# A change to a kernel

A Trainium2 kernel in raw Bass. Each change is traced through the code before it is run; then its result is given, and at the end why.

## The inputs

The reference program's inputs, by name, type and shape:

~~~text
x: float32 [4096, 256]
src: int32 [65536]
dst: int32 [65536]
edge_attr_16: float32 [65536, 16]
edge_weight: float32 [65536]
L0_gnn_vn_emb0: float32 [256]
L0_gnn_We: float32 [5, 16, 256]
L0_gnn_be: float32 [5, 256]
L0_gnn_W1: float32 [5, 256, 512]
L0_gnn_b1: float32 [5, 512]
L0_gnn_W2: float32 [5, 512, 256]
L0_gnn_b2: float32 [5, 256]
L0_gnn_bn_g: float32 [5, 256]
L0_gnn_bn_b: float32 [5, 256]
L0_gnn_bn_m: float32 [5, 256]
L0_gnn_bn_v: float32 [5, 256]
L0_gnn_Wv1: float32 [4, 256, 256]
L0_gnn_bv1: float32 [4, 256]
L0_gnn_vn_g: float32 [4, 256]
L0_gnn_vn_b: float32 [4, 256]
L0_gnn_vn_m: float32 [4, 256]
L0_gnn_vn_v: float32 [4, 256]
L0_gnn_Wv2: float32 [4, 256, 256]
L0_gnn_bv2: float32 [4, 256]
L1_gnn_W_rel: float32 [256, 256]
L1_gnn_b_rel: float32 [256]
L1_gnn_W_root: float32 [256, 256]
L1_gnn_gamma: float32 [256]
L1_gnn_beta: float32 [256]
L2_gnn_W: float32 [256, 256]
L2_gnn_att_src: float32 [8, 32]
L2_gnn_att_dst: float32 [8, 32]
L2_gnn_bias: float32 [256]
L3_gnn_W1: float32 [256, 256]
L3_gnn_b1: float32 [256]
L3_gnn_W2: float32 [256, 256]
L3_gnn_b2: float32 [256]
L3_gnn_W3: float32 [256, 256]
L3_gnn_b3: float32 [256]
~~~

## The kernel

This version passes the check below. Parts that the changes do not touch are left out, as marked.

~~~python
import numpy as np
import concourse.bass as bass
from concourse import mybir
from contextlib import ExitStack
F32 = mybir.dt.float32
I32 = mybir.dt.int32
ALU = mybir.AluOpType
ACT = mybir.ActivationFunctionType
AX = mybir.AxisListType
P = 128
N = 4096
D = 256
# ... lines 13 to 16 left out
HEADS = 8
C = D // HEADS
NB = N // P
# ... lines 20 to 28 left out
GW = D + HEADS
AW = D + HEADS + 1
RW = AW + 3
# ... lines 32 to 35 left out
def build(nc, x, src, dst, edge_attr, edge_weight, vn_emb0, We, be, W1, b1, W2, b2, bn_g, bn_b, bn_m, bn_v,
# ... lines 37 to 39 left out
    with ctx:
# ... lines 41 to 48 left out
        att_table = nc.dram_tensor("att_table", [N, GW], F32, kind="Internal").ap()
        rows_table = nc.dram_tensor("rows_table", [NO * P, U * RW], F32, kind="Internal").ap()
        stack_table = nc.dram_tensor("stack_table", [NO * P, U * P], BF16, kind="Internal").ap()
        H = sb("H", [P, NB * D])
        AGG = sb("AGG", [P, NB * AW])
        Y = sb("Y", [P, NB * D])
# ... lines 55 to 74 left out
        wa_sb = sb("wa_sb", [P, 2, D])
        wb_sb = sb("wb_sb", [P, 2, D])
        b1_col = sb("b1_col", [P, 4])
        rows = sb("rows", [P, 5, D])
# ... lines 79 to 82 left out
        vn = sb("vn", [P, D])
# ... lines 84 to 87 left out
        tab = sb("tab", [P, 2, GW])
# ... lines 89 to 97 left out
        dinv = sb("dinv", [P, NB])
        shared = sb("shared", [P, 12 * D])
        taken = [0]
        def share(cols):
# ... lines 102 to 108 stand in the diff
        stk_f = stk[:, :, :].rearrange("p o n -> p (o n)").bitcast(F32)
        GTp, DTp = stk_f[:, 0:2 * P], stk_f[:, 2 * P:5 * P]
        S_of = (S, stk_f[:, 0:U * P].rearrange("p (u e) -> p u e", u=U),
                w1_sb[:, :, :].rearrange("p a (b e) -> p (a b) e", e=P),
# ... lines 113 to 117 left out
        picks = share(MT * (HEADS + 1)).rearrange("p (t h) -> p t h", t=MT)
        al, cand = (share(U * HEADS).rearrange("p (u h) -> p u h", u=U) for n in range(2))
# ... lines 120 to 158 left out
        o_used = sem("o_used")
        tab_ready = sem("tab_ready")
        stored = [sem("stored0"), sem("stored1")]
# ... lines 162 to 174 left out
        targets_ready, shift_made, decay_ready = sem("targets_ready"), sem("shift_made"), sem("decay_ready")
# ... lines 176 to 191 left out
        def flat(ap):
            return ap.rearrange("p a b -> p (a b)")
        def copied(o, i):
            return nc.vector.tensor_scalar(o, i, 1.0, None, ALU.mult)
# ... lines 196 to 211 left out
        def one_hots(dve, h, blk, c, g):
            dve.wait_ge(onehot_used, c + 4 * g + 4)
            nc.vector.scalar_tensor_tensor(
                S[:, 4 * g:4 * g + 4, :], iota[:, :].unsqueeze(1).to_broadcast([P, 4, P]),
                block_start[:, bass.ds(blk, 1)],
                dst_f[:, bass.ds(U * h + 4 * g, 4)].unsqueeze(2).to_broadcast([P, 4, P]), ALU.add, ALU.is_equal
# ... lines 218 to 220 left out
        def next_indices(act, k, i, ob, scores=None):
            for q in range(U * ob, U * ob + U):
                act.wait_ge(gathered[q], 16 * (NG * k + i + 1))
            if scores:
                scores(i, ob)
            nc.scalar.copy(idx[:, U * ob:U * ob + U],
# ... lines 227 to 230 left out
        def gather_octet(pool, k, i, ob, table, gw, behind=0):
# ... lines 232 to 234 left out
            for q in range(U * ob, U * ob + U):
                nc.gpsimd.indirect_dma_start(
                    ring[:, q, 0:gw], None, table,
                    bass.IndirectOffsetOnAxis(ap=idx[:, q:q + 1], axis=0)).then_inc(gathered[q], 16)
        def gather_rows(pool, k, table, gw, behind=0):
            if k == 0:
                gather_octet(pool, 0, 0, OB - 1, table, gw)
            with pool.Fori(1 if k == 0 else 0, NG) as i:
                for ob in range(OB):
                    gather_octet(pool, k, i, ob, table, gw, behind)
        def edge_pass(kind, k, loads=None, first_work=None, first_dve=None, side=None):
            with nc.Block() as block:
# ... lines 247 to 254 left out
                def _(pe):
                    if first_work:
                        first_work[0](pe)
                    with pe.Fori(0, NG) as i:
                        for ob in range(OB):
                            h = OB * i + ob
                            cnt = pe.value_load(span_row[0:1, bass.ds(2 * h + 1, 1)], min_val=1, max_val=NB)
                            def unit(_, first):
                                c = pe.snap(npe)
                                pe.wait_ge(unit_added, c + 2 * U)
                                for u in range(U):
                                    q = U * ob + u
                                    if first:
# ... lines 268 to 332 left out
        def message_pass(l, loads, loads_behind, first_work, w2, own_loads, next_be):
# ... lines 334 to 339 left out
            with nc.Block() as block:
# ... lines 341 to 439 left out
                def _(act):
                    nc.scalar.copy(whole(AGG, D, AW), whole(Hc)).then_inc(sums_start, 1)
# ... lines 442 to 453 left out
                    def copy(n):
                        act.wait_ge(f_turned, n + 1)
                        nc.scalar.copy(tT[:, 0, :], psT[:, 0:D]).then_inc(f_copied, 1)
                    def move(n, b1, b2):
# ... lines 458 to 461 left out
                        else:
                            act.dma_start(tab[:, 0, 0:D], x[bass.ds(b1 * P, P), :]).then_inc(f_stored, 16)
# ... lines 464 to 519 left out
                def _(dve):
# ... lines 521 to 536 left out
                    def put_in(n, b):
                        dve.wait_ge(f_turned, n)
                        copied(tin[:, 0, :], block_of(AGG, b, AW)).then_inc(f_in, 1)
                    def normalise(b):
# ... lines 541 to 548 left out
                        copied(tab[:, 1, 0:D], hn).then_inc(n_tab, 1)
                        dve.drain()
                        dve.reg_add(nn_dve, nn_dve, 1)
                    def finish(n, b, before):
# ... lines 553 to 555 left out
                        if next_be is not None:
# ... lines 557 to 559 left out
                            nc.vector.tensor_tensor(tab[:, 0, 0:D], hn, next_be[:, :], ALU.add).then_inc(f_tab, 1)
                            nc.vector.tensor_tensor(hn, hn, vn[:, :], ALU.add)
                        else:
# ... lines 563 to 565 left out
                            nc.vector.tensor_tensor(hn, hn, tab[:, 0, 0:D], ALU.add).then_inc(f_tab, 1)
# ... lines 567 to 630 left out
        def conv_pass(n, k, bias, w, loads=None):
# ... lines 632 to 636 left out
            with nc.Block() as block:
# ... lines 638 to 698 left out
                def _(act):
                    nc.scalar.copy(whole(AGG, D, AW), whole(Y)).then_inc(sums_start, 1)
                    act.reg_mov(done_act[0], 0)
                    act.reg_mov(done_act[1], 0)
                    def copy(m):
                        if final:
                            act.wait_ge(f_in, m)
                            nc.scalar.activation(rstd[:, 0:1], mv[:, 0, 1:2],
                                                 ACT.Sqrt, bias=eps[:, 0:1]).then_inc(f_copied, 1)
                        else:
                            act.wait_ge(f_turned, m + 1)
                            nc.scalar.activation(tT[:, 0, :], psT[:, 0:D], ACT.Relu).then_inc(f_copied, 1)
# ... lines 711 to 736 left out
                def _(dve):
# ... lines 738 to 763 left out
                    def finish(m, b):
                        if final:
# ... lines 766 to 769 left out
                            nc.vector.tensor_scalar(tab[:, 0, 0:D], block_of(AGG, b, AW),
                                                    mv[:, 0, 0:1], rstd[:, 0:1],
                                                    ALU.subtract, ALU.mult).then_inc(f_tab, 1)
                        else:
# ... lines 774 to 778 left out
                            copied(tab[:, 0, 0:D], block_of(Y, b)).then_inc(f_tab, 1)
# ... lines 780 to 819 left out
        def attention_pass(k, loads):
# ... lines 821 to 835 left out
            shift_now, shift_new, decay = vn[:, :], be_in[:, :], be_row[:, :]
            am, ad = flat(a_max[:, :, :]), flat(a_dst[:, :, :])
# ... lines 838 to 865 left out
            with nc.Block() as block:
# ... lines 867 to 886 left out
                def _(sp):
                    def store(i, ob):
# ... lines 889 to 910 left out
                def _(pe):
# ... lines 912 to 950 left out
                    def find(b, c):
                        for g in range(2):
                            pe.wait_ge(a_copied, c + U + 4 * g + 4)
                            for u in range(4 * g, 4 * g + 4):
                                ins = nc.tensor.matmul(psO[:, W * u:W * (u + 1)], ST[:, P * u:P * u + P],
                                                       flat(tgt[:, :, :])[:, bass.ds(b * W, W)],
# ... lines 957 to 978 left out
                    def step(i, ob, picking):
                        h = OB * i + ob
                        n = 2 * (i + 1) + ob
                        def sums(c, first, u0, u1):
                            bank = sums_bank(pe, c)
                            for u in range(u0, u1):
                                if first:
                                    if u % 4 == 0:
                                        pe.wait_ge(weighed, U * h + u + 4)
                                elif u % 4 == 0:
                                    pe.wait_ge(b_made, pe.snap(nx_pe) + u + 4)
                                ins = nc.tensor.matmul(bank, S_att[ob if first else OB][:, u, :],
                                                       ring[:, AR + U * (ob % 2) + u, 0:AW],
                                                       start=(u == 0), stop=(u == U - 1))
                                if u % 4 == 3:
                                    ins.then_inc(b_used, 4)
# ... lines 995 to 998 left out
                        sums(c, True, 0, U - 2)
# ... lines 1000 to 1002 left out
                        sums(c, True, U - 2, U)
# ... lines 1004 to 1007 left out
                        with pe.If(cnt > 1):
                            with pe.Fori(1, cnt):
                                c = pe.snap(nb_pe)
                                pe.wait_ge(b_added, c + U)
                                sums(c, False, 0, U)
# ... lines 1013 to 1032 left out
                def _(act):
# ... lines 1034 to 1036 left out
                    def scores(i, ob):
# ... lines 1038 to 1041 left out
                        nc.scalar.copy(gs[:, U * HEADS * ob:U * HEADS * (ob + 1)].rearrange("p (u h) -> p u h", u=U),
                                       gather_slots(ob)[:, :, D:GW]).then_inc(scores_in, 1)
                        nc.scalar.copy(idx[:, U * ob:U * ob + U],
# ... lines 1045 to 1048 left out
                    def hots(h, half):
                        lo, cnt = span_of(act, h)
                        def unit(b, first):
                            c = act.snap(nm_act)
                            q = half if first else 2
                            if first:
# ... lines 1055 to 1069 left out
                    def look_up(i, ob):
                        h = OB * i + ob
                        cnt = act.value_load(span_row[0:1, bass.ds(2 * h + 1, 1)], min_val=1, max_val=NB)
                        def unit(_, first):
                            c = act.snap(na_act)
                            for g in range(2):
                                act.wait_ge(a_turned, c + U + 4 * g + 4)
                                act.wait_ge(a_found, c + 4 * g + 4)
                                nc.scalar.copy(ST[:, 512 * g:512 * g + 512], turnedS[g]).then_inc(a_copied, 4)
                            act.reg_add(na_act, na_act, U)
                        units(act, None, cnt, unit)
                    def exp(i, ob):
                        act.wait_ge(logits, OB * i + ob + 1)
                        nc.scalar.activation(row_slots(ob)[:, :, D:GW], al[:, :, :], ACT.Exp).then_inc(exps, 1)
                    def exp_decay(i):
                        act.wait_ge(shift_made, i + 1)
                        nc.scalar.activation(decay, decay, ACT.Exp).then_inc(decay_ready, 1)
                    def step(i, ob, picking):
                        n = 2 * (i + 1) + ob
                        if not isinstance(i, int):
                            if ob < 2:
                                scores(step_on(i, 1), ob + 2)
                            else:
                                with act.If(i < NG - 2):
                                    scores(step_on(i, 2), ob - 2)
# ... lines 1095 to 1102 left out
                    scores(0, 0)
                    scores(0, 1)
                    hots(0, 0)
                    hots(1, 1)
                    scores(0, 2)
                    scores(0, 3)
# ... lines 1109 to 1112 left out
                    scores(1, 0)
                    exp(0, 0)
                    look_up(0, 1)
                    scores(1, 1)
# ... lines 1117 to 1120 left out
                        step(NG - 1, ob, False)
                @block.vector
                def _(dve):
                    nc.vector.memset(zeros, 0.0).then_inc(zeros_ready, 1)
# ... lines 1125 to 1132 stand in the diff
                    dve.reg_mov(nb_dve, 0)
                    dve.reg_mov(nm_dve, 0)
                    dve.drain()
                    uns = dve.value_load(unsorted_i[0:1, 0:1], min_val=0, max_val=1)
                    def number(n):
# ... lines 1138 to 1140 left out
                        copied(d16[:, :].rearrange("p (q h) -> p q h", h=HEADS),
                               dst_f[:, bass.ds(MT * at_n, MT)].unsqueeze(2).to_broadcast([P, MT, HEADS])
                               ).then_inc(d16_ready, 1)
                    def scan(n):
# ... lines 1145 to 1148 left out
                        with dve.If(uns > 0):
# ... lines 1150 to 1152 left out
                            with dve.Fori(1, P) as s:
                                nc.vector.tensor_tensor(pen[:, :], DT, DTp[:, bass.ds(P - s, P)], ALU.is_equal)
                                dve.drain()
                                nc.vector.tensor_scalar(pen[:, :], pen[:, :], 1.0, BIG, ALU.subtract, ALU.mult)
# ... lines 1157 to 1163 left out
                                nc.vector.tensor_tensor(last[:, :], last[:, :], pen[:, :], ALU.mult)
                                dve.drain()
                        with dve.Else():
# ... lines 1167 to 1169 left out
                            nc.vector.tensor_scalar(pen[:, :], pen[:, :], -BIG, None, ALU.mult)
# ... lines 1171 to 1173 left out
                        nc.vector.tensor_tensor(run[:, :], run[:, :], last[:, :], ALU.mult).then_inc(runs_ready, 1)
                        number(n + 1)
                    def split_picks(n):
# ... lines 1177 to 1180 left out
                        nc.vector.tensor_scalar(picks_b[:, :, PW - 1:PW],
                                                lastT.rearrange("p (t h) -> p t h", h=HEADS)[:, :, 0:1],
                                                FLAG, None, ALU.mult)
                        dve.drain()
                        nc.vector.tensor_tensor(rest_f, runs, part[0], ALU.subtract)
# ... lines 1186 to 1188 left out
                        nc.vector.tensor_tensor(part[2], rest_f, part[1], ALU.subtract).then_inc(picks_ready, 1)
                    def merge(h):
                        lo, cnt = span_of(dve, h)
                        def unit(b, first):
# ... lines 1193 to 1198 left out
                            nc.vector.scalar_tensor_tensor(
                                cand[:, :, :], pv[:, :, PW - 1:PW].to_broadcast([P, U, HEADS]), FLAG,
                                cand[:, :, :], ALU.subtract, ALU.add).then_inc(picks_read, 1)
# ... lines 1202 to 1205 left out
                            a = am[:, bass.ds(b * HEADS, HEADS)]
# ... lines 1207 to 1210 left out
                    def split_into(col, t):
                        tmp = heads(shift_new)
                        parts = [tgt[:, :, W2 * s + col:W2 * s + col + HEADS] for s in range(3)]
                        nc.vector.tensor_copy(parts[0], t)
                        dve.drain()
                        nc.vector.tensor_tensor(tmp, t, parts[0], ALU.subtract)
                        dve.drain()
# ... lines 1218 to 1234 stand in the diff
                    def rescale(i):
                        lo, _ = span_of(dve, OB * i)
                        lo3, cnt3 = span_of(dve, OB * i + OB - 1)
                        count = dve.snap(nc.s_assert_within(lo3 + cnt3 - lo, 1, NB,
                                                            skip_runtime_bounds_check_because="spans follow"))
                        dve.wait_ge(decay_ready, i + 1)
                        def unit(b, first):
                            f = decay[:, bass.ds(b * HEADS, HEADS)]
                            a = AGG[:, bass.ds(b * AW, D)].rearrange("p (h c) -> p h c", h=HEADS)
                            nc.vector.tensor_tensor(a, a, f.unsqueeze(2).to_broadcast([P, HEADS, C]), ALU.mult)
                            a = AGG[:, bass.ds(b * AW + D, HEADS)]
                            nc.vector.tensor_tensor(a, a, f, ALU.mult)
                        units(dve, lo, count, unit)
                        dve.drain()
                    def add_sums():
# ... lines 1250 to 1252 left out
                        a = AGG[:, bass.ds(in_range(dve.snap(last_blk)) * AW, AW)]
                        nc.vector.tensor_tensor(a, a, sums_bank(dve, c + U), ALU.add).then_inc(b_added, U)
                    def look_up(ob, h, b, first):
                        c = dve.snap(na_dve)
                        for g in range(2):
                            if first:
# ... lines 1259 to 1272 left out
                    def exponents(i, ob):
# ... lines 1274 to 1279 left out
                        nc.vector.tensor_tensor(al[:, :, :], row_slots(ob)[:, :, D:GW], found[:, :, 0:HEADS], ALU.add)
                        dve.drain()
                        nc.vector.scalar_tensor_tensor(al[:, :, :], al[:, :, :], 0.2, al[:, :, :],
                                                       ALU.mult, ALU.max)
                        dve.drain()
                        nc.vector.tensor_tensor(al[:, :, :], al[:, :, :], found[:, :, HEADS:2 * HEADS],
                                                ALU.subtract).then_inc(logits, 1)
                    def step(i, ob, picking):
# ... lines 1288 to 1290 left out
                        for g in range(2):
                            r = row_slots(ob)[:, 4 * g:4 * g + 4, :]
                            hv = r[:, :, 0:D].rearrange("p u (h c) -> p u h c", h=HEADS)
                            nc.vector.tensor_tensor(
                                hv, hv, r[:, :, D:GW].unsqueeze(3).to_broadcast([P, 4, HEADS, C]),
                                ALU.mult).then_inc(weighed, 4)
                        add_sums()
                        if ob == 0:
                            dve.drain()
                            rescale(i)
                        if picking:
# ... lines 1302 to 1308 stand in the diff
                        ahead(i, ob, 1, exponents)
                        if picking:
                            merge(2 * n)
                        cnt = dve.snap(cnt_dve[ob])
# ... lines 1313 to 1324 left out
                            again(1, True)
                            with dve.If(cnt > 2):
                                with dve.Fori(2, cnt) as j:
                                    again(j, False)
# ... lines 1329 to 1334 stand in the diff
                    for n in range(2):
                        scan(n)
# ... lines 1337 to 1343 stand in the diff
                    exponents(0, 0)
                    look_up_first(0, 1)
                    look_up_rest(0, 1)
                    with dve.Fori(0, NG - 1) as i:
# ... lines 1348 to 1352 left out
        def staged(eng, *stages):
            ramp = max(2, (len(stages) + 1) // 2 * 2)
            for b in range(ramp):
                for s, stage in enumerate(stages):
                    if b >= s:
                        stage(b - s, (b - s) % 2, (b - s) // 2)
            with eng.Fori(ramp // 2, NB // 2) as j:
                for q in range(2):
                    for s, stage in enumerate(stages):
                        stage(2 * j + (q - s), (q - s) % 2, j + (q - s) // 2)
            for b in range(NB, NB + ramp):
                for s, stage in enumerate(stages):
                    if b - s < NB:
                        stage(b - s, (b - s) % 2, (b - s) // 2)
# ... lines 1367 to 1373 stand in the diff
            def free(b):
                return NB * m + b + 1
            def rest(b, q, hb):
                pass
            with nc.Block() as block:
# ... lines 1379 to 1385 stand in the diff
                        for q in range(2):
                            sp.wait_ge(stored[q], 16 * ((NB // 2) * (st + 1) + 1))
                        sp.sem_inc(loads_seen, 1)
                @block.gpsimd
                def _(pool):
                    def add(b, q, hb):
                        pool.wait_ge(o_used, ready(b))
                        pool.wait_ge(stored[q], 16 * ((NB // 2) * st + hb + 1))
                        pool_post(pool, b, q).then_inc(tab_ready, 1)
                    if pool_post:
                        staged(pool, add)
                @block.vector
                def _(dve):
                    def before(b, q, hb):
                        dve.wait_ge(t_done, free(b))
# ... lines 1401 to 1408 stand in the diff
                def _(pe):
                    def turn(b, q, hb):
                        pe.wait_ge(t_in, ready(b))
# ... lines 1412 to 1416 left out
                    def result(b, q, hb):
                        pe.wait_ge(t_copied, ready(b))
                        pe.wait_ge(o_used, free(b))
                        for f in range(2):
                            ins = nc.tensor.matmul(result_of(q, width), tT[:, q, P * f:P * f + P],
                                                   weights[:, f, 0:width], start=(f == 0), stop=(f == 1))
                        ins.then_inc(o_done, 1)
                    def add_rows(b, q, hb):
                        pe.wait_ge(o_used, ready(b))
# ... lines 1426 to 1428 left out
                    staged(pe, turn, result, *([rest, add_rows] if sum_rows else []))
                @block.scalar
                def _(act):
                    def copy(b, q, hb):
# ... lines 1433 to 1445 stand in the diff
                def _(dve):
                    for step in steps:
                        step()
                        dve.drain()
        def on_scalar(steps):
            with nc.Block() as block:
                @block.scalar
                def _(act):
                    for step in steps:
                        step()
                        act.drain()
        def on_tensor(steps):
            with nc.Block() as block:
                @block.tensor
                def _(pe):
                    for step in steps:
# ... lines 1462 to 1469 stand in the diff
            with nc.Block() as block:
                @block.sync
                def _(sp):
# ... lines 1473 to 1475 left out
        def copy_in(sp, s, count, *copies):
            for o, i in copies:
                sp.dma_start(o, i).then_inc(s, 16)
            count[0] += 16 * len(copies)
            sp.wait_ge(s, count[0])
# ... lines 1481 to 1483 left out
        scratch = flat(w1_sb[:, :, :])
        iota_t = scratch[:, 0:P].bitcast(I32)
        start_t = scratch[:, P:P + NB].bitcast(I32)
        with nc.Block() as block:
            @block.sync
            def _(sp):
# ... lines 1490 to 1493 left out
                sp.dma_start(AGG[:, 0:NO * P].rearrange("p (h v) -> p h v", v=P),
# ... lines 1495 to 1501 left out
            def _(pe):
# ... lines 1503 to 1512 left out
                pe.sem_inc(stored[0], 16)
                pe.sem_inc(stored[1], 16)
                for s in (t_in, t_done, t_copied, o_done, o_used):
# ... lines 1516 to 1525 left out
            def _(act):
                act.reg_mov(nf_act, 1)
                act.dma_start(vn[:, :], row_bcast(vn_emb0)).then_inc(first_rows, 16)
                act.dma_start(be_row[:, :], row_bcast(be[0])).then_inc(first_rows, 16)
                for c in range(4):
                    act.dma_start(whole(H)[:, 8 * c:8 * c + 8, :],
                                  x.rearrange("(b p) f -> p b f", p=P)[:, 8 * c:8 * c + 8, :]).then_inc(x_in[c], 16)
            @block.vector
            def _(dve):
# ... lines 1535 to 1543 left out
                nc.vector.memset(ring[:, :, AW - 1:RW], 1.0)
# ... lines 1545 to 1547 left out
        pairs_t = flat(w2_odd[:, :, :])
        on_vector([
# ... lines 1550 to 1561 left out
        on_vector([
# ... lines 1563 to 1580 left out
        on_vector([
# ... lines 1582 to 1591 left out
            lambda: nc.vector.tensor_scalar(mixed, last_of, -1.0, NB - 1.0, ALU.mult, ALU.add),
            lambda: nc.vector.scalar_tensor_tensor(last_of, mixed, flag, last_of, ALU.mult, ALU.add),
            lambda: nc.vector.scalar_tensor_tensor(mixed, first_of, flag, first_of, ALU.mult, ALU.subtract),
            lambda: nc.vector.tensor_tensor(last_of, last_of, mixed, ALU.add),
            lambda: nc.vector.tensor_scalar_add(last_of, last_of, 1.0),
            lambda: nc.vector.scalar_tensor_tensor(mixed, last_of, float(NB), mixed, ALU.mult, ALU.subtract),
            lambda: nc.vector.tensor_copy(span_pairs[:, :, 0:1], mixed.unsqueeze(2)),
            lambda: nc.vector.tensor_copy(span_pairs[:, :, 1:2], last_of.unsqueeze(2)),
# ... lines 1600 to 1605 left out
        on_vector([
# ... lines 1607 to 1620 left out
        def of_octet(part, h, copies):
            return part[:, P * (h % 2):P * (h % 2) + P].rearrange("p (u f) -> p u f", u=U).unsqueeze(2).to_broadcast(
# ... lines 1623 to 1667 left out
        with nc.Block() as block:
# ... lines 1669 to 1674 left out
            def _(dve):
# ... lines 1676 to 1685 left out
                for hp in range(NO // 2):
# ... lines 1687 to 1689 left out
                    hb, mb, lb = parts_of(hp)
# ... lines 1691 to 1720 left out
            def _(act):
                def high_part(h):
# ... lines 1723 to 1725 left out
                    nc.scalar.copy(stacked(h, 0, 3), of_octet(parts_of(h // 2)[0], h, 3)).then_inc(stk_high, 1)
                act.wait_ge(src_in, 16)
                nc.scalar.copy(idx[:, :], src_i[:, 0:RING]).then_inc(idx_ready, OB)
                high_part(0)
                for h in range(NO):
# ... lines 1731 to 1735 left out
                    nc.scalar.copy(stk[:, h % OB, :], turned_b[h % 2]).then_inc(stk_copied, 1)
# ... lines 1737 to 1757 left out
        def layer(l, last_layer):
# ... lines 1759 to 1796 left out
            def first_dve(dve):
# ... lines 1798 to 1826 left out
                nc.vector.tensor_tensor(vtin, psV[:, 0:D], vn[:, :], ALU.add).then_inc(vn_dve, 1)
                dve.wait_ge(vn_pe, VPE * l + 2)
                nc.vector.tensor_scalar(vtT, psT[:, 0:D], 1.0, None, ALU.mult).then_inc(vn_dve, 1)
# ... lines 1830 to 1834 left out
                nc.vector.tensor_scalar(vtT, psT[:, 0:D], 1.0, None, ALU.mult).then_inc(vn_dve, 1)
# ... lines 1836 to 1855 left out
        def layer_norm(store=None, t=AGG, pitch=AW):
# ... lines 1857 to 1898 left out
        def on_both(*steps, stats_too=False):
            cut = 21
            with nc.Block() as block:
                @block.vector
                def _(dve):
                    for step in steps:
                        step(nc.vector, 0, cut)
                        dve.drain()
                    if stats_too:
                        for b in range(cut):
                            block_stats(b)
                        dve.wait_ge(pool_rows, both_count[0] + 1)
                        for b in range(cut, NB):
                            block_stats(b)
                @block.gpsimd
                def _(pool):
                    for step in steps:
                        step(nc.gpsimd, cut, NB)
                        pool.drain()
                    pool.sem_inc(pool_rows, 1)
            both_count[0] += 1
        pool_rows = sem("pool_rows")
        both_count = [0]
        H, Y = Y, H
        def col_w(w):
            return w.rearrange("(f p) n -> p f n", p=P)
        wg = hT[:, :, 0:GW + HEADS]
# ... lines 1926 to 1930 left out
        def second_loads(sp):
# ... lines 1932 to 1934 left out
            for o, i in ((rows[:, 0, :], row_bcast(gamma)), (rows[:, 1, :], row_bcast(beta)),
                         (rows[:, 2, :], row_bcast(gat_bias)), (hT[:, :, 0:D], col_w(gat_W)),
# ... lines 1937 to 1951 left out
        def copy_weights(dve):
            dve.wait_ge(weights_in, 16 * 3)
            dve.wait_ge(weights_turned, 1)
            for s_ in range(2):
                for f in range(2):
                    ins = nc.vector.tensor_copy((wa_sb, wb_sb)[s_][:, f, :], turned_weight(s_, f))
# ... lines 1958 to 1961 left out
        def root_start(act):
            for t in (root_copied, root_done, root_used):
                act.sem_inc(t, 1)
            nc.scalar.copy(flat(tin[:, :, :]), H[:, 0:2 * D]).then_inc(root_in, 1)
# ... lines 1966 to 1983 left out
        def root_act(act, i, ob):
            if ob == 1:
                act.wait_ge(root_turned, i + 1)
                act.wait_ge(root_done, i + 1)
                nc.scalar.copy(flat(tT[:, :, :]), psT[:, 0:2 * D]).then_inc(root_copied, 1)
            if ob == 3:
                nc.scalar.copy(flat(tin[:, :, :]), pair(H, i + 1)).then_inc(root_in, 1)
        def root_dve(dve, i, ob):
            if ob == 3:
                dve.wait_ge(root_done, i + 2)
                nc.vector.tensor_tensor(pair(Y, i).rearrange("p (b f) -> p b f", f=D),
                                        psO[:, 0:2 * D].rearrange("p (b f) -> p b f", f=D),
                                        over(bias_row[:, :], 2), ALU.add).then_inc(root_used, 1)
# ... lines 1997 to 1999 left out
        def pre_second(dve, b, q):
            return copied(tin[:, q, :], blk(AGG, b, D, AW))
        def to_agg(dve, b, q):
            return nc.vector.tensor_tensor(blk(AGG, b, D, AW), result_of(q), blk(Y, b), ALU.add)
        node_phase(0, pre_second, to_agg, sum_rows=lambda b: blk(AGG, b, D, AW))
        squares_pool, squares_dve, squared = sem("squares_pool"), sem("squares_dve"), sem("squared")
        def rows_of(t, b0, b1, pitch=D):
            return whole(t, D, pitch)[:, b0:b1, :]
        def sums(b0, b1):
            return rows_of(AGG, b0, b1, AW)
        on_vector([lambda: nc.vector.tensor_scalar(scale_row[:, :], psA[:, 0:D], 1.0 / N, None, ALU.mult)])
# ... lines 2011 to 2013 left out
        with nc.Block() as block:
            @block.vector
            def _(dve):
                for g in dve_groups:
                    r = sums(GRP * g, GRP * g + GRP)
                    nc.vector.tensor_tensor(r, r, over(scale_row[:, :], GRP), ALU.subtract).then_inc(squares_dve, 1)
                prod = tin2[:, :, :]
                for r, scores in ((0, D), (1, D + HEADS)):
                    nc.vector.tensor_tensor(prod, hT[:, :, 0:D], att_rows[:, r:r + 1, :].to_broadcast([P, 2, D]),
                                            ALU.mult)
                    dve.drain()
                    for f in range(2):
                        nc.vector.tensor_reduce(hT[:, f, scores:scores + HEADS],
# ... lines 2027 to 2029 left out
            def _(pool):
                for g in pool_groups:
                    r = sums(GRP * g, GRP * g + GRP)
                    nc.gpsimd.tensor_tensor(r, r, over(scale_row[:, :], GRP), ALU.subtract).then_inc(squares_pool, 1)
            @block.scalar
            def _(act):
                for g in range(NB // GRP):
# ... lines 2037 to 2040 left out
                    nc.scalar.activation(rows_of(Y, GRP * g, GRP * g + GRP), sums(GRP * g, GRP * g + GRP), ACT.Square
                                         ).then_inc(squared, 1)
            @block.tensor
            def _(pe):
                for b in range(NB):
                    if b % GRP == 0:
                        pe.wait_ge(squared, b // GRP + 1)
                    nc.tensor.matmul(psV[:, 0:D], ones[:, :], Y[:, D * b:D * b + D],
                                     start=(b == 0), stop=(b == NB - 1))
        on_scalar([lambda: nc.scalar.activation(scale_row[:, :], psV[:, 0:D], ACT.Sqrt, bias=eps[:, 0:1],
                                                scale=1.0 / N)])
        on_vector([lambda: nc.vector.reciprocal(scale_row[:, :], scale_row[:, :]),
                   lambda: nc.vector.tensor_tensor(scale_row[:, :], scale_row[:, :], rows[:, 0, :], ALU.mult)])
        def relu(e, b0, b1):
            return e.tensor_scalar(sums(b0, b1), sums(b0, b1), 0.0, None, ALU.max)
        def add_h(e, b0, b1):
            return e.tensor_tensor(sums(b0, b1), sums(b0, b1), rows_of(H, b0, b1), ALU.add)
        def relu_add(e, b0, b1):
            if e is nc.vector:
                return e.scalar_tensor_tensor(sums(b0, b1), sums(b0, b1), 0.0, rows_of(H, b0, b1), ALU.max, ALU.add)
            relu(e, b0, b1)
            e.drain()
            return add_h(e, b0, b1)
        on_both(lambda e, b0, b1: e.tensor_tensor(sums(b0, b1), sums(b0, b1), over(scale_row[:, :], b1 - b0),
                                                  ALU.mult),
                lambda e, b0, b1: e.tensor_tensor(sums(b0, b1), sums(b0, b1), over(rows[:, 1, :], b1 - b0), ALU.add),
                relu_add, relu_add, stats_too=True)
        layer_norm()
        def pre_h(dve, b, q):
# ... lines 2070 to 2116 stand in the diff
        layer_norm()
        def dv(b):
            return dinv[:, bass.ds(b, 1)] if not isinstance(b, int) else dinv[:, b:b + 1]
        def post_conv(dve, b, q):
            return nc.vector.tensor_scalar(blk(Y, b), result_of(q), dv(b), None, ALU.mult)
        def table_conv(pool, b, q):
            return nc.gpsimd.tensor_copy(tab[:, q, 0:D], blk(Y, b))
        def store_conv(sp, b, q):
            return sp.dma_start(node_rows(b), tab[:, q, 0:D])
        def third_weights(sp):
            copy_in(sp, block_copied, block_count, (wa_sb[:, :, :], col_w(gW3)))
        node_phase(2, pre_h, post_conv, store=store_conv, st=1, pool_post=table_conv, weights=wa_sb)
        for n in range(3):
            conv_pass(n, L + 2 + n, conv_bias[n], (wb_sb, wa_sb, None)[n], third_weights if n == 0 else None)
# ... lines 2131 to 2149 left out
~~~

## The check

Each version is built for the chip and then run in the instruction-level simulator with its race detector on. The run must end, and the outputs must be finite and agree with the reference within bounds. A version can fail by a data race, a semaphore race, a deadlock, NaN or inf, wrong values, a read of memory that it has not written, or a refusal by the build. The simulator fills memory that was never written with NaN and refuses most reads of bytes that still belong to an earlier tile.

## Change 1, to the kernel above

~~~diff
--- before.py
+++ after.py
@@ -102,7 +102,7 @@
             taken[0] += cols
             assert taken[0] <= 12 * D
             return shared[:, taken[0] - cols:taken[0]]
-        a_src, a_dst, a_max, ex_self = (share(NB * HEADS).rearrange("p (b h) -> p b h", h=HEADS) for n in range(4))
+        inverse, a_dst, a_max = (share(NB * HEADS).rearrange("p (b h) -> p b h", h=HEADS) for n in range(3))
         gs = share(RING * HEADS)
         tgt = share(NB * 3 * HEADS).bitcast(BF16).rearrange("p (b w) -> p b w", b=NB)
         d16 = share(P)
@@ -1125,8 +1125,7 @@
                     nc.vector.memset(DTp[:, 0:P], -1.0)
                     nc.vector.memset(DTp[:, 2 * P:3 * P], -2.0)
                     nc.vector.memset(GTp[:, 0:P], 0.0)
-                    nc.vector.tensor_copy(a_max[:, :, :], a_src[:, :, :])
-                    nc.vector.memset(AGG[:, :], 0.0)
+                    nc.vector.tensor_copy(a_max[:, :, :], whole(AGG, HEADS, AW, D))
                     nc.vector.memset(psT[:, 0:AW], 0.0)
                     dve.reg_mov(last_blk, 0)
                     dve.reg_mov(na_dve, 0)
@@ -1218,17 +1217,13 @@
                         nc.vector.tensor_copy(parts[1], tmp)
                         dve.drain()
                         return nc.vector.tensor_tensor(parts[2], tmp, parts[1], ALU.subtract)
-                    def new_shift(first):
+                    def new_shift():
                         nc.vector.tensor_tensor(shift_new, am, ad, ALU.add)
                         dve.drain()
                         nc.vector.scalar_tensor_tensor(shift_new, shift_new, 0.2, shift_new, ALU.mult, ALU.max)
                         dve.drain()
-                        if first:
-                            nc.vector.memset(decay, 0.0).then_inc(shift_made, 1)
-                        else:
-                            nc.vector.tensor_tensor(decay, shift_now, shift_new, ALU.subtract
-                                                    ).then_inc(shift_made, 1)
-                            dve.drain()
+                        nc.vector.tensor_tensor(decay, shift_now, shift_new, ALU.subtract).then_inc(shift_made, 1)
+                        dve.drain()
                         copied(shift_now, shift_new)
                         dve.drain()
                         split_into(HEADS, heads(shift_now)).then_inc(targets_ready, 1)
@@ -1302,7 +1297,7 @@
                             scan(n)
                         if ob == 2 and not isinstance(i, int):
                             dve.wait_ge(octet_found, OB * i + OB)
-                            new_shift(False)
+                            new_shift()
                         ahead(i, ob, 2, look_up_first)
                         if picking:
                             split_picks(n)
@@ -1329,6 +1324,12 @@
                         if picking:
                             merge(2 * n + 1)
                         ahead(i, ob, 2, look_up_rest)
+                    nc.vector.memset(whole(AGG, HEADS, AW, D), 1.0)
+                    nc.vector.memset(whole(AGG, 1, AW, GW), 0.0)
+                    nc.vector.tensor_tensor(shift_now, am, ad, ALU.add)
+                    dve.drain()
+                    nc.vector.scalar_tensor_tensor(shift_now, shift_now, 0.2, shift_now, ALU.mult, ALU.max)
+                    dve.drain()
                     split_into(0, a_dst[:, :, :])
                     dve.drain()
                     number(0)
@@ -1337,7 +1338,7 @@
                         split_picks(n)
                         merge(2 * n)
                         merge(2 * n + 1)
-                    new_shift(True)
+                    new_shift()
                     dve.drain()
                     look_up_first(0, 0)
                     look_up_rest(0, 0)
@@ -1367,7 +1368,7 @@
         turned = (psT, psV)
         def result_of(q, width=D):
             return psE[:, 512 * (2 + q):512 * (2 + q) + width]
-        def node_phase(m, pre, post, store=None, st=0, pool_post=None, weights=wa_sb, width=D, act_table=None,
+        def node_phase(m, pre, post, store=None, st=0, pool_post=None, weights=wa_sb, width=D, own_rows=False,
                        sum_rows=None):
             def ready(b):
                 return NB * m + b + 3
@@ -1379,7 +1380,10 @@
                 @block.sync
                 def _(sp):
                     def put(b, q, hb):
-                        sp.wait_ge(tab_ready, NB * st + b + 1)
+                        if own_rows:
+                            sp.wait_ge(o_used, ready(b))
+                        else:
+                            sp.wait_ge(tab_ready, b + 1)
                         store(sp, b, q).then_inc(stored[q], 16)
                     if store:
                         staged(sp, put)
@@ -1401,8 +1405,6 @@
                         pre(dve, b, q).then_inc(t_in, 1)
                     def after(b, q, hb):
                         dve.wait_ge(o_done, ready(b))
-                        if act_table:
-                            dve.wait_ge(stored[q], 16 * ((NB // 2) * st + hb + 1))
                         post(dve, b, q).then_inc(o_used, 1)
                     staged(dve, before, rest, after)
                 @block.tensor
@@ -1433,13 +1435,7 @@
                         act.wait_ge(t_done, ready(b))
                         act.wait_ge(o_done, free(b))
                         nc.scalar.copy(tT[:, q, :], turned[q][:, 0:D]).then_inc(t_copied, 1)
-                    def table(b, q, hb):
-                        act.wait_ge(o_used, ready(b))
-                        act_table(act, b, q).then_inc(tab_ready, 1)
-                    if act_table:
-                        staged(act, copy, rest, rest, table)
-                    else:
-                        staged(act, copy)
+                    staged(act, copy)
         def on_vector(steps):
             with nc.Block() as block:
                 @block.vector
@@ -1462,8 +1458,8 @@
                         step()
         def blk(t, b, w=D, pitch=D):
             return t[:, bass.ds(b * pitch, w)] if not isinstance(b, int) else t[:, b * pitch:b * pitch + w]
-        def whole(t, w=D, pitch=D):
-            return t[:, 0:NB * pitch].rearrange("p (b f) -> p b f", f=pitch)[:, :, 0:w]
+        def whole(t, w=D, pitch=D, col=0):
+            return t[:, 0:NB * pitch].rearrange("p (b f) -> p b f", f=pitch)[:, :, col:col + w]
         def over(row, nb=NB):
             return row.unsqueeze(1).to_broadcast([P, nb, D])
         def dma_block(*copies):
@@ -2070,47 +2066,28 @@
             return copied(tin[:, q, :], blk(H, b))
         def post_att(dve, b, q):
             r = result_of(q, GW + HEADS)
-            for n, scores in enumerate((a_src, a_dst)):
-                nc.vector.tensor_copy(blk(flat(scores[:, :, :]), b, HEADS, HEADS),
-                                      r[:, D + HEADS * n:D + HEADS * n + HEADS])
-            return copied(tab[:, q, :], r[:, 0:GW])
-        def table_att(act, b, q):
-            return nc.scalar.copy(blk(Y, b), tab[:, q, 0:D])
+            nc.vector.tensor_copy(blk(flat(a_dst[:, :, :]), b, HEADS, HEADS), r[:, GW:GW + HEADS])
+            return copied(blk(AGG, b, GW, AW), r[:, 0:GW])
         def store_att(sp, b, q):
             t = att_table[bass.ds(b * P, P), :] if not isinstance(b, int) else att_table[b * P:b * P + P, :]
-            return sp.dma_start(t, tab[:, q, :])
-        node_phase(1, pre_h, post_att, store=store_att, st=0, act_table=table_att, weights=wg,
-                   width=GW + HEADS)
+            return sp.dma_start(t, blk(AGG, b, GW, AW))
+        node_phase(1, pre_h, post_att, store=store_att, weights=wg, width=GW + HEADS, own_rows=True)
         conv_bias = [rows[:, r, :] for r in (3, 4, 0)]
         attention_pass(L + 1, lambda sp: copy_in(
             sp, block_copied, block_count, (wa_sb[:, :, :], col_w(gW1)), (wb_sb[:, :, :], col_w(gW2)),
             *((r, row_bcast(g)) for r, g in zip(conv_bias, (gb1, gb2, gb3)))))
-        aS, aD, eS = (flat(t[:, :, :]) for t in (a_src, a_dst, ex_self))
+        den, count = whole(AGG, HEADS, AW, D), whole(AGG, 1, AW, GW)
         on_vector([
-            lambda: nc.vector.tensor_tensor(eS, aS, aD, ALU.add),
-            lambda: nc.vector.scalar_tensor_tensor(eS, eS, 0.2, eS, ALU.mult, ALU.max),
-            lambda: nc.vector.tensor_tensor(eS, eS, vn[:, :], ALU.subtract),
-        ])
-        on_scalar([lambda: nc.scalar.activation(eS, eS, ACT.Exp)])
-        den = AGG[:, 0:NB * AW].rearrange("p (b f) -> p b f", f=AW)[:, :, D:GW]
-        count = AGG[:, 0:NB * AW].rearrange("p (b f) -> p b f", f=AW)[:, :, AW - 1:AW]
-        y4 = Y[:, :].rearrange("p (k c) -> p k c", c=C)
-        def own_rows(e, b0, b1):
-            y = y4[:, b0 * HEADS:b1 * HEADS, :]
-            return e.tensor_tensor(y, y, eS[:, b0 * HEADS:b1 * HEADS].unsqueeze(2).to_broadcast(
-                [P, (b1 - b0) * HEADS, C]), ALU.mult)
-        def add_y(e, b0, b1):
-            return e.tensor_tensor(rows_of(Y, b0, b1), rows_of(Y, b0, b1), sums(b0, b1), ALU.add)
-        on_both(own_rows, add_y)
-        on_vector([
-            lambda: nc.vector.tensor_tensor(ex_self[:, :, :], ex_self[:, :, :], den, ALU.add),
-            lambda: nc.vector.tensor_scalar_add(eS, eS, 1e-16),
-            lambda: nc.vector.reciprocal(eS, eS),
+            lambda: nc.vector.tensor_scalar_add(inverse[:, :, :], den, 1e-16),
+            lambda: nc.vector.reciprocal(flat(inverse[:, :, :]), flat(inverse[:, :, :])),
             lambda: nc.vector.tensor_scalar_add(dinv[:, :], count.rearrange("p b o -> p (b o)"), 1.0),
         ])
-        on_both(own_rows,
-                lambda e, b0, b1: e.tensor_tensor(sums(b0, b1), rows_of(Y, b0, b1), over(rows[:, 2, :], b1 - b0),
-                                                  ALU.add),
+        def weigh_rows(e, b0, b1):
+            r = sums(b0, b1).rearrange("p b (h c) -> p b h c", h=HEADS)
+            return e.tensor_tensor(r, r, inverse[:, b0:b1, :].unsqueeze(3).to_broadcast([P, b1 - b0, HEADS, C]),
+                                   ALU.mult)
+        on_both(weigh_rows,
+                lambda e, b0, b1: e.tensor_tensor(sums(b0, b1), sums(b0, b1), over(rows[:, 2, :], b1 - b0), ALU.add),
                 add_h, stats_too=True)
         on_scalar([lambda: nc.scalar.activation(dinv[:, :], dinv[:, :], ACT.Sqrt)])
         on_vector([lambda: nc.vector.reciprocal(dinv[:, :], dinv[:, :])])
~~~

### Trace

1. Hunks in order.
 - Shared area: `a_src` and `ex_self` go; `inverse` takes the first 256 columns.
 - `a_max` is copied from AGG columns D:GW; the memset of all of AGG goes.
 - `new_shift` loses its first-time branch; its two calls follow.
 - Added on the vector engine: AGG columns 256:264 to 1.0, column 264 to 0.0, and `shift_now` from `am` and `ad`.
 - `node_phase`: `act_table` becomes `own_rows`; the waits on `tab_ready` and `stored` change; the scalar `table` stage goes.
 - `whole` gets `col`.
 - `post_att` writes AGG and `store_att` reads it; the epilogue works on AGG, `inverse` and `dinv`.

2. Shared offsets. Before, the four shares began at 0, 256, 512 and 768. Now `inverse` is at 0, `a_dst` at 256 and `a_max` at 512, so the two kept names stay in place. `gs` moves from 1024 to 768. Usage shrinks by 256 columns, so `assert taken[0] <= 12 * D` still holds. No printed line after the change reads `a_src` or `ex_self`. Lines 821 to 835 and 838 to 865 are left out.

3. Phase 1 result. `AW` is 265 and `GW` is 264. `copied(blk(AGG, b, GW, AW), r[:, 0:GW])` writes columns 265b to 265b+263: first 0..263, middle (b=16) 4240..4503, last (b=31) 8215..8478, inside 32*265 = 8480. The source has 272 fp32 columns in a 512-column bank. VectorE may read PSUM and write SBUF. The increment of `o_used` hangs on this second instruction, the one that produces the stored bytes.

4. Does the store start too early? `put` waits `o_used` at `ready(b)` = 32+b+3, which is 35 for b=0, 51 for b=16 and 66 for b=31. The tensor engine's `free(b)` is `ready(b)-2`, and PE and DVE use the same pair, so the initial two units and 32 per phase give exactly `ready(b)` after block b's post. The count rises only on the vector queue, in block order. The wait therefore covers block b's AGG write.

5. Is an AGG row overwritten while its DMA reads it? Each block has its own columns, so the removed `stored` wait in `after`, which protected the two-slot `tab`, has no counterpart to protect. After the stores, sync waits `stored[q]` at 16*((16)*(0+1)+1) = 272. Each starts at 16 and gets 16 stores of 16, reaching 272, the total of everything issued. The Trainium skill's DMA page says the full count means the data landed. The memset to 1.0 is in a later Block, past that wait.

6. The DMA operand is `blk(AGG, b, GW, AW)` with a register offset inside the partition, 1060 bytes per block, element aligned. Dim 0 carries the partitions and the run stays inside the row, as the skill's DMA rules ask. Destination is 128 rows of 264 in `att_table`, same shape.

7. Phase 2 counts. `tab_ready` was incremented 32 times by the removed scalar stage, and `put` in phase 2 waited 32+b+1. Now nothing in phase 1 increments it, and `put` waits b+1. Pool's `add` increments once per block: 1 for b=0, 32 for b=31. Both old phase waits began at their own base, so no printed pass in between adds to it. Pool's wait for a free `tab` slot, `16 * ((NB // 2) * 1 + hb + 1)`, is 272 for hb=0, already met by phase 1's stores, and 288 for hb=1 by phase 2's first. This closes without a hang.

8. Scalar stages. `staged(act, copy)` keeps the `t_copied` count. The table stage incremented only `tab_ready`, dealt with above. Y is no longer filled in phase 1; in the printed code its next writer is `post_conv`, before `whole(Y)` is read in `conv_pass`.

9. Start of attention. `tensor_copy(a_max, whole(AGG, HEADS, AW, D))` reads columns 256:264, the source scores written in phase 1, which replaces `a_src`. Could the memset to 1.0 overtake that read? `dve.drain()` before `uns` stands between. Column coverage: 0:256 hold the node's own rows, 256:264 are 1.0, 264 is 0.0. All 265 are written, so `add_sums` meets no NaN.

10. `shift_now = am + ad`: `am` is drained and `ad` is from the earlier block. A drain precedes the in-place leaky step, and another follows. `shift_now` is `vn`, 256 columns = 32*8. No printed attention load writes `vn`. `split_into(0, ...)` uses only `shift_new` as scratch, so `shift_now` survives to `new_shift`. Whether an unseen scratch shares `vn` is not shown.

11. First `new_shift()`. `merge` has run for octets 0 to 3 (n = 0, 1). `shift_new` is leaky(max + dst), so `decay = shift_now - shift_new` is at most 0, and exactly 0 for blocks not merged. A drain separates each write from its reader. `shift_made` rises once here and once per loop trip at ob=2, as before: 1 + (NG-1). Scalar exponentiates `decay`, giving values in (0, 1], no inf.

12. Does the rescale touch all blocks with nonzero decay, and before any sum? `step(0, 0)` runs `add_sums` first, which adds the zeroed `psT` to block 0, then a drain, then `rescale(0)` over the span of octets 0 to 3, just the merged blocks. It scales 0:256 and 256:264 and leaves the count column. Group 0's sums come later. In a middle group, `step(i, 0)` adds the last pending sum under the old shift and then rescales by `decay` i. The last call is `rescale(NG-1)`, waiting `decay_ready` at NG, matching the total. So the self term ends as exp(self - final shift), the quantity the removed `eS` computed.

13. Epilogue. `den` is columns 256:264 with self included, so `inverse = 1/(den + 1e-16)` equals the old reciprocal of `ex_self + den`. `count + 1.0` starts from 0, giving the same degree. The three instructions run in `on_vector` with drains.

14. `weigh_rows` has three free dims, blocks x 8 x 32 at steps 265, 32, 1, with `inverse` at steps 8, 1, 0. Is this legal? The kept `hv` multiply has the same rank and broadcast on VectorE. On GpSimd the operands are SBUF only, and each core keeps its own partitions. Vector takes blocks 0:21 and Pool 21:32, so AGG writes are disjoint, and each step ends with a drain. The bias add and `add_h` then follow in place, as the old chain did from Y.

15. Name check: `whole` is defined before `attention_pass` is called; `own_rows` as a parameter meets no leftover function. `y4`, `eS` and `add_y` are not used in any printed later line.

16. Weighing: no printed place fails. The riskiest new access is AGG serving as DMA source and then being reset to 1.0; it closes with `sp.wait_ge(stored[q], 16 * ((NB // 2) * (st + 1) + 1))`. The arithmetic of the self term agrees with the removed version. What remains is hidden aliasing of `vn` and the register-offset SBUF operand. The forecast is a pass.

Verdict before the run: it passes the check (chance of passing: 88 in 100).

### Result

The version passed the check.

## Why change 1 passed

A near version deadlocked:

~~~text
DeadlockException: Deadlock detected!
simulate(): machine quiescent with 5 timeline(s) still parked — deadlock:
  Core 0: PL waits for SP, SP waits for PL.
  The program has branches, so an instruction said to be still to come may never run.
  Core 0: PL is stuck at I-29685 (FusedRegOps, just before kernel.py:2100): stored0 (Sem183) is 272 and must be >= 288. SP I-23454 (DMACopy, kernel.py:2102) would add 16, but SP is stuck at it; 1 more instruction would add to it.
[cut]
~~~

From that version to this one:

~~~diff
--- before.py
+++ after.py
@@ -1384,5 +1384,5 @@
                             sp.wait_ge(o_used, ready(b))
                         else:
-                            sp.wait_ge(tab_ready, NB * st + b + 1)
+                            sp.wait_ge(tab_ready, b + 1)
                         store(sp, b, q).then_inc(stored[q], 16)
                     if store:
~~~

The change breaks most easily at the count of `tab_ready`. The removed scalar stage raised it once per block, 32 times in phase 1, and the removed form of `put` in phase 2 waited `NB * st + b + 1`, which is 33 for block 0 with `st=1`. Now `post_att` writes AGG, `put` of phase 1 waits `o_used`, and the only printed increment left is Pool's `pool_post(pool, b, q).then_inc(tab_ready, 1)`. The wait `tab_ready, b + 1` asks 1 to 32, which Pool's 32 increments meet.

The near version kept the old base. Phase 1 leaves each `stored` semaphore at 16 + 16 * 16 = 272. Pool's wait asks 272 for blocks 0 and 1, so `tab_ready` reaches 2. For block 2 it asks 288, which needs the first store of phase 2, and that store's queue waits for 33. The message says so: `stored0 (Sem183) is 272 and must be >= 288`, and "PL waits for SP, SP waits for PL".

The rule comes from the code: where a wait is to count a phase's own increments, its base must equal the increments that remain before them. Both old bases fit the old code, since the scalar stage supplied the 32.

The trace in hindsight. The forecast was right. Step 7 decided it: it saw that nothing in phase 1 raises `tab_ready` any more, that the new wait is `b+1`, and that Pool asks `272 for hb=0` and 288 for hb=1. The near run shows the same 272 and 288. Step 4 took the two initial units of `o_used` from a count, as the line that gives them is left out. Step 12 took `psT` as the bank of the first `add_sums`, which is not printed. The pass settles the doubts of steps 10 and 16 about `vn` aliasing and the register-offset operand, in the simulator only; a chip was not run.

To carry over. When a change removes one producer of a semaphore shared by two phases, recount every later wait whose base included that producer's increments, and follow the counterpart's wait to the first trip that needs the other side.
